# A change to a kernel

A Trainium2 kernel in raw Bass. Each change is traced through the code before it is run; then its result is given, and at the end why.

## The inputs

The reference program's inputs, by name, type and shape:

~~~text
L0_attn_x: float32 [1, 2048, 128]
L0_attn_W1: float32 [256, 128]
L0_attn_b1: float32 [256]
L0_attn_W2: float32 [128, 256]
L0_attn_b2: float32 [128]
L0_attn_Wq: float32 [128, 128]
L0_attn_Wk: float32 [128, 128]
L0_attn_Wv: float32 [128, 128]
L0_attn_Wo: float32 [128, 128]
L0_ffn_w_gate: int32 [384, 128]
L0_ffn_w_up: int32 [384, 128]
L0_ffn_w_down: int32 [128, 384]
L0_c: float32 [1, 128]
L0_wmod: float32 [128, 768]
~~~

## The kernel

This version passes the check below. Parts that the changes do not touch are left out, as marked.

~~~python
from contextlib import ExitStack
import numpy as np
import concourse.bass as bass
from concourse import mybir
F32, BF16, I32 = mybir.dt.float32, mybir.dt.bfloat16, mybir.dt.int32
ALU = mybir.AluOpType
ACT = mybir.ActivationFunctionType
AX = mybir.AxisListType
T, D, H = 2048, 128, 16
DH = D // H
P = 128
NT = T // P
BT = 512
NB = T // BT
TPB = BT // P
GH = 4
NG = H // GH
VW = 2 * DH
PARTS = 3
SHIFT_ROW = 96
HID = 384
NM = HID // P
MH = 2 * D // P
STEPS = NG * NT
EPS, LN_EPS = 1e-6, 1e-5
FFN_SCALE = 1.0 / 127.0
HEADROOM = 48.0
ARENA = 41 * 256
# ... lines 29 to 35 stand in the diff
    def __init__(self, eng, sem, start=0):
        self.eng, self.sem, self.start, self.n = eng, sem, start, 0
    def did(self, ins):
        ins.then_inc(self.sem, 1)
        self.n += 1
    def after(self):
        self.eng.wait_ge(self.sem, self.start + self.n)
def build(nc, x, columns, wmod, fixed, w1t, w2t, w_att, wgt, wut, wdt, out):
    with ExitStack() as ctx:
        def sb(name, shape, dt=F32):
            return ctx.enter_context(nc.sbuf_tensor(name, shape, dt))
        def sem(name):
            return ctx.enter_context(nc.semaphore(name))
        q_scr = nc.dram_tensor("q_scr", (PARTS, D, T), BF16, kind="Internal").ap()
        k_scr = nc.dram_tensor("k_scr", (H, PARTS, DH, T), BF16, kind="Internal").ap()
        shift_scr = nc.dram_tensor("shift_scr", (H, PARTS, T), BF16, kind="Internal").ap()
        w1_sb = sb("w1_sb", [P, MH * P])
        w2_sb = sb("w2_sb", [P, MH, D])
        w_att_sb = sb("w_att_sb", [P, 4, D])
        wk_sb, wv_sb, wq_sb, wo_sb = (w_att_sb[:, i, :] for i in range(4))
        wmod_sb = sb("wmod_sb", [P, 6 * D])
        mod = sb("mod", [P, 6 * D])
        fixed_sb = sb("fixed_sb", [P, P + H])
        ident_sb = fixed_sb[:, 0:P]
        hs_sb = fixed_sb[:, P:P + H]
        ones_bf = sb("ones_bf", [P, T], BF16)
# ... lines 62 to 67 stand in the diff
        mhalf = sb("mhalf", [P, NT])
        wg_f, wu_f = sb("wg_f", [P, HID]), sb("wu_f", [P, HID])
        wd_f = sb("wd_f", [P, NM, D])
        x_tm = sb("x_tm", [P, NT, D])
        K_op = sb("K_op", [P, H, T], BF16)
        Q_op = sb("Q_op", [P, 2 * H * BT], BF16)
        V_op = sb("V_op", [P, NT, H * VW + VW])
        probs = sb("probs", [P, 4, 2 * BT])
        O_sb = sb("O_sb", [P, NG, BT])
        arena = sb("arena", [P, ARENA])
        at = [0]
        def tmp(words, *shape, dt=F32):
            v = arena[:, at[0]:at[0] + words]
            at[0] += words
            assert at[0] <= ARENA
            if dt != F32:
                v = v.bitcast(dt)
            if len(shape) == 2:
                v = v.rearrange("p (a b) -> p a b", a=shape[0])
            return v
        num_T = tmp(BT)
        den_T = tmp(BT)
        over = at[0]
        h_tm = tmp(NT * D, NT, D)
        sp_tm = tmp(NT * D, NT, D)
# ... lines 93 to 110 stand in the diff
        at[0] = over
        rec_T = tmp(BT)
        att_T = tmp(BT)
        junk = tmp(BT)
        x1 = tmp(BT, TPB, D)
        sp1 = tmp(BT, TPB, D)
        sq1 = tmp(BT, TPB, D)
        h2 = tmp(BT, TPB, D)
        h2_T = tmp(BT)
        th = [tmp(BT) for _ in range(NM)]
        gl = [tmp(BT) for _ in range(NM)]
        hid = tmp(NM * BT, NM, BT)
        y = tmp(BT, TPB, D)
        stat = sb("stat", [P, NT, 6])
        mv = sb("mv", [P, NT, 2])
        small = sb("small", [P, 16, NT])
        (rstd, n2, a2, y0, yc, t1, t2, rt, u, ln_u, nmr, dv0, inn, dn, fac, spare) = \
            (small[:, i, :] for i in range(16))
        kmax = sb("kmax", [P, 8])
        ok = sb("ok", [P, 3, NB])
        flag_f = sb("flag_f", [P, 4])
        flag_i = sb("flag_i", [P, 2], I32)
        mx = sb("mx", [P, TPB, H])
        ps = ctx.enter_context(nc.psum_tensor("ps", [P, 8, 512], F32))
        def bank(i):
            return ps[:, i, :]
# ... lines 137 to 143 stand in the diff
        k_stored q_stored v_done kmax_ready bound shift_ready shift_stored K_filled Q_filled Q_loaded ones_ready
        scores exped pv_done o_evac norm wo_ps h2_done h2T_ps h2T_done gate_ps up_ps gate_th
# ... lines 146 to 152 stand in the diff
        o_in = [sem(f"o_in{g}") for g in range(NG)]
        K_loaded = [sem(f"K_loaded{g}") for g in range(NG)]
        def q_slot(s):
            return lambda h: Q_op[:, bass.ds(s * (H * BT) + h * BT, BT)]
        block = ctx.enter_context(nc.Block())
        QUERY_LOADS = PARTS * PARTS + 1
        @block.sync
        def _(sp):
            xt = x.rearrange("(t p) d -> p t d", p=P)
            for b in range(NB):
                sp.dma_start(x_tm[:, TPB * b:TPB * (b + 1), :], xt[:, TPB * b:TPB * (b + 1), :]).then_inc(x_in[b], 16)
            for dst, src in ((fixed_sb[:, :], fixed), (w1_sb[:, :], w1t), (w2_sb[:, :, :], w2t),
                             (w_att_sb[:, :, :], w_att)):
                sp.dma_start(dst, src).then_inc(S["w_in"], 16)
            for dst, src in ((wg_i, wgt), (wu_i, wut), (wd_i, wdt)):
                sp.dma_start(dst, src).then_inc(S["ffn_in"], 16)
# ... lines 169 to 176 stand in the diff
                    sp.dma_start(K_op[PARTS * DH * a:PARTS * DH * (a + 1), GH * g:GH * (g + 1), :], src)\
                        .then_inc(K_loaded[g], 16)
            def load_q(slot, b, loaded):
                q3 = Q_op[:, slot * H * BT:(slot + 1) * H * BT].rearrange("p (h t) -> p h t", h=H)
                tb = slice(b * BT, (b + 1) * BT)
# ... lines 182 to 210 stand in the diff
            def gather(Bk, g):
                sp.wait_ge(S["o_evac"], NG * Bk + g + 1)
                if Bk % NB and g == 0:
                    sp.wait_ge(S["norm"], Bk)
                for j in range(GH):
                    rows = slice(GH * DH * g + DH * j, GH * DH * g + DH * (j + 1))
                    sp.dma_start(num_T[rows, :], O_sb[32 * j:32 * j + DH, g, :]).then_inc(o_in[g], 16)
                    sp.dma_start(den_T[rows, :], O_sb[32 * j + DH:32 * j + 2 * DH, g, :]).then_inc(o_in[g], 16)
            ot = out.rearrange("(t p) d -> p t d", p=P)
            def store(Bk):
                b = Bk % NB
                sp.wait_ge(S["y_ready"], Bk + 1)
                sp.dma_start(ot[:, TPB * b:TPB * (b + 1), :], y).then_inc(S["y_stored"], 16)
            def blocks(p):
                for b in range(NB):
# ... lines 226 to 228 left out
                    if b + 1 < NB:
                        if not p:
                            sp.wait_ge(q_st[b + 1], 16)
                            sp.wait_ge(shift_st[b + 1], 16)
                            sp.wait_ge(S["Q_filled"], 2)
                        sp.wait_ge(S["Q_loaded"], 16 * QUERY_LOADS * (Bk + 1))
# ... lines 235 to 241 stand in the diff
                            store(Bk - 1)
                gather(NB * (p + 1) - 1, NG - 1)
                store(NB * (p + 1) - 1)
                sp.wait_ge(S["y_stored"], 16 * NB * (p + 1))
            blocks(0)
            sp.wait_ge(S["flag_ready"], 1)
            with sp.If(sp.value_load(flag_i[0:1, 0:1], min_val=0, max_val=1)):
                sp.wait_ge(S["max_zero"], 1)
                for b in range(NB):
                    sp.wait_ge(S["max_taken"], NT * GH * b + 1)
# ... lines 252 to 261 stand in the diff
            pool.memset(half[:, :], 0.5).then_inc(S["const_ready"], 1)
            pool.memset(mhalf[:, :], -0.5).then_inc(S["const_ready"], 1)
            pool.memset(V_op[:, :, :], 1.0).then_inc(S["ones_ready"], 1)
            pool.wait_ge(S["const_ready"], 2)
# ... lines 266 to 269 left out
            def fill_k(g):
                hg = slice(GH * g, GH * (g + 1))
                pool.memset(K_op[64:96, hg, :].bitcast(F32), 0.0).then_inc(S["K_filled"], 1)
                pool.wait_ge(S["K_filled"], 2 * g + 1)
                pool.memset(K_op[96:128, hg, :].bitcast(F32), ONE_PAIR).then_inc(S["K_filled"], 1)
                pool.wait_ge(S["K_filled"], 2 * g + 2)
            pool.wait_ge(S["ones_ready"], 1)
# ... lines 277 to 282 stand in the diff
                pool.wait_ge(S["q_lo"], b + 1)
                pool.dma_start(q_scr[:, :, b * BT:(b + 1) * BT].rearrange("a f t -> f a t"), q_parts[b % 2])\
                    .then_inc(q_st[b], 16)
            pool.wait_ge(S["m2_ps"], NB)
            pool.memset(Q_op[64:128, H * BT:2 * H * BT].bitcast(F32), 0.0).then_inc(S["Q_filled"], 1)
# ... lines 288 to 294 stand in the diff
                root(small[:, 3, r4], small[:, 4, r4], mhalf[:, r4], 2 * Bk + 2, "epow_in", "epow_out")
            with pool.Fori(0, NB) as b:
                tail_roots(b)
            pool.wait_ge(S["flag_ready"], 1)
            with pool.If(pool.value_load(flag_i[0:1, 0:1], min_val=0, max_val=1)):
                pool.memset(Q_op[96:128, 0:H * BT].bitcast(F32), 0.0).then_inc(S["max_zero"], 1)
# ... lines 301 to 303 left out
        def _(act):
            act.dma_start(cols[:, 0:6], columns).then_inc(S["c_in"], 16)
            act.dma_start(wmod_sb[:, :], wmod).then_inc(S["wmod_in"], 16)
            act.wait_ge(S["c_in"], 16)
            act.activation(silu_c[:, 0:1], c_c, ACT.Exp, scale=-1.0).then_inc(S["silu_ready"], 1)
            def copy_hT(b):
                act.wait_ge(S["hT_ps"], b + 1)
                act.activation(hT[:, b, :], bank(b % 2), ACT.Identity, bias=mmu_c).then_inc(S["hT_sb"], 1)
            def tanh1(b):
                for m in range(MH):
# ... lines 314 to 323 stand in the diff
            root(rt, spare, 1)
            act.wait_ge(S["stat_ready"], 1)
# ... lines 326 to 336 stand in the diff
            root(dn, inn, 4)
            act.wait_ge(S["ln_in"], 1)
            act.activation(ln_u, u, ACT.Ln).then_inc(S["ln_out"], 1)
# ... lines 340 to 385 stand in the diff
            def block_steps(Bk, tails):
                for j in range(STEPS):
                    for half_ in range(2):
                        u = 2 * j + half_
                        act.wait_ge(S["scores"], Bk * 2 * STEPS + u + 1)
                        act.activation(probs[:, 2 * (j % 2) + half_, :], slot_bank(u % 3), ACT.Exp)\
# ... lines 392 to 397 left out
            def copy_h2(Bk):
                act.wait_ge(S["h2T_ps"], Bk + 1)
                act.activation(h2_T, M_bank, ACT.Identity).then_inc(S["h2T_done"], 1)
            def gate(Bk, m, from_bank):
                act.wait_ge(S["gate_ps"], Bk * NM + m + 1)
                act.activation(th[m], from_bank, ACT.Tanh, scale=0.5).then_inc(S["gate_th"], 1)
            def blocks(p):
# ... lines 405 to 409 left out
                for m in range(NM):
                    gate(last, m, bank(m))
# ... lines 412 to 416 left out
        def _(pe):
            pe.wait_ge(S["mod_ready"], 1)
            pe.wait_ge(S["wmod_in"], 16)
            for i in range(2):
                ins = pe.matmul(bank(6 + i)[:, 0:3 * D], silu_b[:, :], wmod_sb[:, 3 * D * i:3 * D * (i + 1)],
                                start=True, stop=True)
            ins.then_inc(S["pe_mod"], 1)
            pe.wait_ge(S["w_in"], 16 * 4)
            def transposes(src, b, done):
                for t in range(TPB):
                    ins = pe.transpose(bank(b % 2)[:, P * t:P * (t + 1)], src[:, TPB * b + t, :], ident_sb)
                ins.then_inc(S[done], 1)
            def metric_T(b):
                pe.wait_ge(S["h_ready"], b + 1)
                if b >= 2:
                    pe.wait_ge(S["hT_sb"], b - 1)
                transposes(h_tm, b, "hT_ps")
# ... lines 434 to 456 stand in the diff
                if b >= 2:
                    pe.wait_ge(S["vT_sb"], b - 1)
                transposes(sp_tm, b, "vT_ps")
            def k_of(b):
# ... lines 461 to 474 stand in the diff
                ins.then_inc(S["v_ps"], 1)
            def nk(b):
# ... lines 477 to 517 stand in the diff
                g, kt = divmod(j, NT)
                if kt == 0 and start:
                    pe.wait_ge(K_loaded[g], 16 * PARTS)
                queries = q_slot(Bk % 2)
                for half_ in range(2):
# ... lines 523 to 527 left out
                    for i in range(2):
                        h = GH * g + 2 * half_ + i
                        ins = pe.matmul(slot_bank(u % 3)[:, i, :], K_op[:, h, P * kt:P * (kt + 1)], queries(h),
                                        start=True, stop=True)
                    ins.then_inc(S["scores"], 1)
            def product(Bk, j):
# ... lines 534 to 537 left out
                for i in range(GH):
                    h = GH * g + i
                    ins = pe.matmul(O_bank[32 * i:32 * (i + 1), :], V_op[:, kt, VW * h:VW * h + 32],
                                    probs[:, 2 * (j % 2) + i // 2, BT * (i % 2):BT * (i % 2 + 1)],
                                    start=kt == 0, stop=kt == NT - 1, tile_position=(0, 32 * i))
                if kt == NT - 1:
                    ins.then_inc(S["pv_done"], 1)
            def t_wo(Bk):
                pe.wait_ge(S["norm"], Bk + 1)
                for t in range(TPB):
                    ins = pe.matmul(M_bank[:, P * t:P * (t + 1)], att_T[:, P * t:P * (t + 1)], wo_sb,
                                    start=True, stop=True)
                ins.then_inc(S["wo_ps"], 1)
            def t_transpose(Bk):
                pe.wait_ge(S["h2_done"], Bk + 1)
                for t in range(TPB):
                    ins = pe.transpose(M_bank[:, P * t:P * (t + 1)], h2[:, t, :], ident_sb)
                ins.then_inc(S["h2T_ps"], 1)
# ... lines 556 to 564 left out
            def t_down(Bk, to):
                pe.wait_ge(S["glu_done"], Bk * NM + NM)
                for t in range(TPB):
                    for m in range(NM):
                        ins = pe.matmul(to[:, P * t:P * (t + 1)], hid[:, m, P * t:P * (t + 1)], wd_f[:, m, :],
                                        start=m == 0, stop=m == NM - 1)
                ins.then_inc(S["down_ps"], 1)
# ... lines 572 to 587 left out
                        if j == AT_DOWN:
                            t_down(Bk - 1, M_bank)
            def blocks(p):
# ... lines 591 to 596 stand in the diff
                product(last, STEPS - 1)
                t_wo(last)
                t_transpose(last)
                for m in range(NM):
                    t_gate(last, m, bank(m))
                    t_up(last, m, bank(3 + m))
                if p == 0:
                    pe.wait_ge(S["flag_in"], 1)
                    pe.matmul(M_bank[0:1, 0:1], flag_f[:, 0:1], flag_f[:, 1:2], start=True, stop=True)\
                        .then_inc(S["flag_ps"], 1)
# ... lines 607 to 613 stand in the diff
                q_all = q_slot(0)
                with pe.Fori(0, NB) as b:
                    pe.wait_ge(S["max_loaded"], 16 * PARTS * PARTS * (b + 1))
                    for h in range(H):
                        for t in range(TPB):
                            pe.wait_ge(S["max_taken"], b * (H * TPB) + h * TPB + t + 1)
                            for i in range(NB):
                                ins = pe.matmul(bank(i), q_all(h)[:, P * t:P * (t + 1)],
                                                K_op[:, h, BT * i:BT * (i + 1)], start=True, stop=True)
                            ins.then_inc(S["max_scores"], 1)
                    pe.wait_ge(S["max_taken"], (b + 1) * (H * TPB) + 1)
                    for t in range(TPB):
                        ins = pe.transpose(M_bank[0:H, P * t:P * (t + 1)], mx[:, t, :], ident_sb)
                    ins.then_inc(S["max_T"], 1)
                blocks(1)
        @block.vector
        def _(dve):
# ... lines 631 to 633 left out
            def split_shift(c, sf, parts):
                c.after()
                c.did(dve.tensor_copy(parts[:, 0, :], sf))
                c.after()
                c.did(dve.tensor_tensor(sf, sf, parts[:, 0, :], ALU.subtract))
                c.after()
                c.did(dve.tensor_copy(parts[:, 1, :], sf))
                c.after()
                dve.tensor_tensor(parts[:, 2, :], sf, parts[:, 1, :], ALU.subtract).then_inc(S["shift_ready"], 1)
            def newton(dst, rough, a, tmp_):
                vec.did(dve.reciprocal(tmp_, rough))
                vec.after()
                vec.did(dve.scalar_tensor_tensor(tmp_, a, 0.5, tmp_, ALU.mult, ALU.mult))
# ... lines 647 to 652 left out
            for b in range(NB):
# ... lines 654 to 656 left out
                if b == 1:
                    dve.wait_ge(S["silu_ready"], 1)
# ... lines 659 to 662 left out
                    dve.tensor_scalar(silu_b[:, :], ones_bf[:, 0:P], silu_c[:, 0:1], c_c, ALU.mult, ALU.mult)\
                        .then_inc(S["mod_ready"], 1)
# ... lines 665 to 668 left out
            dve.tensor_scalar(spare, mv[:, :, 1], LN_EPS, None, ALU.add).then_inc(S["root_in"], 1)
            dve.wait_ge(S["pe_mod"], 1)
# ... lines 671 to 679 left out
            dve.scalar_tensor_tensor(nmr, mv[:, :, 0], -1.0, rstd, ALU.mult, ALU.mult).then_inc(S["stat_ready"], 1)
# ... lines 681 to 690 left out
            for b in range(NB):
# ... lines 692 to 695 left out
                dve.tensor_tensor(hb, hb, row3(0, TPB), ALU.add).then_inc(S["h_ready"], 1)
# ... lines 697 to 704 left out
            dve.tensor_scalar(a2, n2, 1.0, EPS, ALU.add, ALU.add).then_inc(S["root_in"], 1)
# ... lines 706 to 711 left out
            dve.scalar_tensor_tensor(t2, yc, 1.0, t1, ALU.add, ALU.mult).then_inc(S["root_in"], 1)
            vec.did(dve.tensor_tensor(dv0, y0, yc, ALU.subtract))
            vec.after()
            dve.wait_ge(S["root_in"], 3)
            vec.did(dve.tensor_tensor(t1, dv0, dv0, ALU.mult))
            vec.after()
            vec.did(dve.tensor_tensor(t1, n2, t1, ALU.subtract))
# ... lines 719 to 723 left out
            dve.tensor_tensor(u, yc, rt, ALU.add).then_inc(S["ln_in"], 1)
            dve.wait_ge(S["root_out"], 4)
            newton(dn, dn, inn, t1)
            vec.did(dve.tensor_scalar(t1, dn, EPS, None, ALU.add))
# ... lines 728 to 731 left out
            vec.did(dve.scalar_tensor_tensor(fac, ln_u, 0.001, fac, ALU.max, ALU.mult))
            vec.after()
            vec.did(dve.tensor_tensor(sp_tm[:, :, 0], dv0, fac, ALU.mult))
            for b in range(NB):
                for t in range(TPB * b, TPB * (b + 1)):
                    ins = dve.tensor_scalar(sp_tm[:, t, 1:D], sp_tm[:, t, 1:D], fac[:, t:t + 1], None, ALU.mult)
                    if t % TPB < TPB - 1:
                        vec.did(ins)
                ins.then_inc(S["v_ready"], 1)
            def metric(b):
                dve.wait_ge(S["m2_sb"], b + 1)
                vec.did(dve.tensor_scalar(g_fm[:, b, :], g_fm[:, b, :], 0.1, eta_c, ALU.mult, ALU.add))
                vec.after()
                vec.did(dve.scalar_tensor_tensor(g_fm[:, b, :], g_fm[:, b, :], -1.0, g_fm[:, b, :],
                                                 ALU.mult, ALU.max))
# ... lines 747 to 818 stand in the diff
                    dve.wait_ge(o_in[g], 16 * 2 * GH * Bk)
                dve.tensor_copy(O_sb[:, g, :], O_bank).then_inc(S["o_evac"], 1)
            TAIL_STEPS = 29
            class Tail:
# ... lines 823 to 825 left out
                def normalise(self):
# ... lines 827 to 829 left out
                    c.did(dve.reciprocal(rec_T, den_T))
                    c.did(dve.tensor_scalar(junk, den_T, SUM_FLOOR, None, ALU.is_ge, ALU.min, accum_out=ok[:, 1, 0:1]))
                    c.after()
                    dve.tensor_tensor(att_T, num_T, rec_T, ALU.mult).then_inc(S["norm"], 1)
                    c.did(dve.tensor_scalar(junk, num_T, BIG, None, ALU.is_le, ALU.min, accum_out=ok[:, 1, 1:2]))
                    c.after()
                    c.did(dve.tensor_scalar(junk, num_T, -BIG, None, ALU.is_ge, ALU.min, accum_out=ok[:, 1, 2:3]))
                    c.after()
                    c.did(dve.tensor_tensor(ok[:, 0, 0:3], ok[:, 0, 0:3], ok[:, 1, 0:3], ALU.min))
                def residual(self):
# ... lines 840 to 844 left out
                    c.did(dve.tensor_scalar(flat, M_bank, 0.1, 8.0, ALU.mult, ALU.min))
# ... lines 846 to 848 left out
                    for t in range(TPB):
                        c.did(dve.tensor_tensor_reduce(sq1[:, t, 1:D], sp1[:, t, 1:D], sp1[:, t, 1:D], 1.0, 0.0,
                                                       ALU.mult, ALU.add, var[:, t:t + 1]))
                    c.after()
                    dve.tensor_scalar(arg, var, 1.0, EPS, ALU.add, ALU.add).then_inc(S["epow_in"], 1)
# ... lines 854 to 867 left out
                    dve.tensor_scalar(var, mv[:, r4, 1], LN_EPS, None, ALU.add).then_inc(S["epow_in"], 1)
# ... lines 869 to 875 left out
                    dve.tensor_tensor(h2, h2, row3(3, TPB), ALU.add).then_inc(S["h2_done"], 1)
                def gated(self, m, gates):
                    n = self.Bk * NM + m
                    dve.wait_ge(S["gate_th"], n + 1)
                    dve.scalar_tensor_tensor(gl[m], th[m], 1.0, gates, ALU.add, ALU.mult).then_inc(S["gated"], 1)
                def glu(self, m, ups):
# ... lines 882 to 884 left out
                    dve.tensor_tensor(hid[:, m, :], ups, gl[m], ALU.mult).then_inc(S["glu_done"], 1)
                def result(self, downs):
# ... lines 887 to 892 left out
                    dve.tensor_tensor(y, y, x1, ALU.add).then_inc(S["y_ready"], 1)
                    assert c.n == TAIL_STEPS, c.n
            def blocks(p):
                for g in range(NG - 1):
                    evacuate(NB * p, g)
                if p == 0:
                    for b in range(NB):
                        dve.wait_ge(q_st[b], 16)
                        dve.wait_ge(shift_st[b], 16)
# ... lines 902 to 917 left out
                if p == 0:
                    tail.c.after()
                    dve.tensor_reduce(flag_f[:, 0:1], ok[:, 0, 0:3], AX.X, ALU.min).then_inc(S["flag_in"], 1)
                tail.residual()
                for m in range(NM):
                    tail.gated(m, bank(m))
                    tail.glu(m, bank(3 + m))
# ... lines 925 to 928 left out
                tail.result(bank(6))
# ... lines 930 to 932 left out
            with dve.If(dve.value_load(flag_i[0:1, 0:1], min_val=0, max_val=1)):
                MAX_STEPS = 4
                with dve.Fori(0, NB) as b:
                    for h in range(H):
                        for t in range(TPB):
                            dve.wait_ge(S["max_scores"], b * (H * TPB) + h * TPB + t + 1)
                            dve.tensor_reduce(mx[:, t, h:h + 1], ps[:, 0:NB, :], AX.XY, ALU.max)\
                                .then_inc(S["max_taken"], 1)
# ... lines 941 to 947 stand in the diff
_NAMES = ["x", "columns", "wmod", "fixed", "w1t", "w2t", "w_att", "wgt", "wut", "wdt"]
def kernel(**inputs):
    import concourse.bacc as _bacc
# ... lines 951 to 956 left out
    heads = np.repeat(np.eye(H, dtype=np.float32), DH, axis=0)
    lay = {
        "x": a["L0_attn_x"][0],
        "columns": np.concatenate([a["L0_attn_b1"].reshape(MH, P).T, a["L0_attn_b2"].reshape(D, 1), eta, -mu,
# ... lines 961 to 964 left out
        "w2t": a["L0_attn_W2"].T.reshape(MH, P, D).transpose(1, 0, 2),
# ... lines 966 to 979 left out
~~~

## The check

Each version is built for the chip and then run in the instruction-level simulator with its race detector on. The run must end, and the outputs must be finite and agree with the reference within bounds. A version can fail by a data race, a semaphore race, a deadlock, NaN or inf, wrong values, a read of memory that it has not written, or a refusal by the build. The simulator fills memory that was never written with NaN and refuses most reads of bytes that still belong to an earlier tile.

## Change 1, to the kernel above

~~~diff
--- before.py
+++ after.py
@@ -29,7 +29,7 @@
 SUM_FLOOR = 2.0 ** -86
 BIG = 1.0e38
 AT_WO, AT_TR, AT_GATE, AT_UP, AT_DOWN = 7, 14, (18, 22, 27), (20, 25, 30), 37
-NQ_BANK = (7, 0, 1, 4)
+M1_BANK, M2_BANK, NQ_BANK = ((2, 3), (4, 5), (6, 7), (7, 6)), (6, 7, 6, 7), (2, 3, 4, 5)
 AT_Q = (4, 12, 20)
 ONE_PAIR = float(np.array([0x3F803F80], np.uint32).view(np.float32)[0])
 class Chain:
@@ -62,6 +62,7 @@
         cols = sb("cols", [P, 8])
         b1_c, b2_c, eta_c, mmu_c, c_c, eta_s = cols[:, 0:2], cols[:, 2:3], cols[:, 3:4], cols[:, 4:5], cols[:, 5:6], \
             cols[:, 6:7]
+        hs_bf = sb("hs_bf", [P, H], BF16)
         silu_c = sb("silu_c", [P, 2])
         silu_b = sb("silu_b", [P, P])
         half = sb("half", [P, NT])
@@ -93,18 +94,20 @@
         g_fm = tmp(NB * BT, NB, BT)
         q_parts = [tmp(PARTS * BT // 2, PARTS, BT, dt=BF16) for _ in range(2)]
         shift_f = [O_sb[0:H, b, :] for b in range(NB)]
-        shift_parts = [tmp(PARTS * BT // 2, PARTS, BT, dt=BF16)[0:H, :, :] for _ in range(2)]
+        shift_bf = tmp(NB * BT // 2, NB, BT, dt=BF16)[0:H, :, :]
+        shift_parts = shift_bf[:, 0:PARTS, :]
         vT = h_tm.rearrange("p (b a) d -> p b (a d)", b=NB)
         spare_sp = sp_tm.rearrange("p (b a) d -> p b (a d)", b=NB)
-        qf, rq = spare_sp[:, 0, :], spare_sp[:, 1, :]
-        sqqs = [num_T, den_T]
+        qfs = [spare_sp[:, 0, :], spare_sp[:, 1, :]]
+        rqs = [spare_sp[:, 2, :], spare_sp[:, 3, :]]
+        sqqs = [v[:, BT // 2 * i:BT // 2 * (i + 1)].bitcast(BF16) for v in (num_T, den_T) for i in range(2)]
         second = Q_op[:, H * BT:2 * H * BT].bitcast(F32)
         hT = second[:, 0:NB * BT].rearrange("p (a b) -> p a b", a=NB)
         m1s = second[:, NB * BT:NB * BT + 2 * MH * BT].rearrange("p (a m b) -> p a m b", a=2, m=MH)
         k_parts = [probs[:, i, 0:PARTS * BT // 2].bitcast(BF16).rearrange("p (a b) -> p a b", a=PARTS)
-                   for i in range(2)]
+                   for i in range(2)] + [tmp(PARTS * BT // 2, PARTS, BT, dt=BF16)]
         rks = [probs[:, 2, 0:BT], probs[:, 2, BT:2 * BT]]
-        sqks = [probs[:, 3, 0:BT], probs[:, 3, BT:2 * BT]]
+        sqks = [probs[:, 3, BT // 2 * b:BT // 2 * (b + 1)].bitcast(BF16) for b in range(NB)]
         junk2 = probs[:, 3, BT:2 * BT]
         wg_i, wu_i = wg_f[:, :].bitcast(I32), wu_f[:, :].bitcast(I32)
         wd_i = wd_f[:, :, :].rearrange("p a b -> p (a b)").bitcast(I32)
@@ -137,7 +140,7 @@
         def slot_bank(s):
             return ps[:, 2 * s:2 * s + 2, :]
         O_bank, M_bank = bank(6), bank(7)
-        names = """c_in wmod_in w_in ffn_in const_ready pe_mod mod_ready silu_ready ffn_ready
+        names = """c_in wmod_in w_in hs_ready ffn_in const_ready pe_mod mod_ready silu_ready ffn_ready
         vec root_in root_out stat_ready xn_done ln_in ln_out h_ready v_ready
         hT_ps hT_sb m1_ps m1_sb m2_ps m2_sb vT_ps vT_sb k_ps q_ps v_ps
         k_hi k_res k_mid k_lo q_f q_hi q_res q_mid q_lo k_sq q_sq nk_ps nk_done nq_ps
@@ -146,7 +149,7 @@
         gated glu_done down_ps y_ready y_stored tail epow_in epow_out flag_in flag_ps flag_ready
         max_loaded shift_saved max_zero max_scores max_taken max_T""".split()
         S = {n: sem(n) for n in names}
-        k_st = [[sem(f"k_st{i}{n}") for n in range(PARTS)] for i in range(2)]
+        k_st = [[sem(f"k_st{i}{n}") for n in range(PARTS)] for i in range(3)]
         q_st = [sem(f"q_st{b}") for b in range(NB)]
         shift_st = [sem(f"shift_st{b}") for b in range(NB)]
         x_in = [sem(f"x_in{b}") for b in range(NB)]
@@ -169,8 +172,8 @@
             def store_k(b):
                 for n, part in enumerate(("k_hi", "k_mid", "k_lo")):
                     sp.wait_ge(S[part], b + 1)
-                    sp.dma_start(k_scr[:, n, :, b * BT:(b + 1) * BT], k_parts[b % 2][:, n, :])\
-                        .then_inc(k_st[b % 2][n], 16)
+                    sp.dma_start(k_scr[:, n, :, b * BT:(b + 1) * BT], k_parts[b % 3][:, n, :])\
+                        .then_inc(k_st[b % 3][n], 16)
             def load_k(g):
                 src = k_scr[GH * g:GH * (g + 1), :, :, :].rearrange("h a i t -> (a i) h t")
                 for a in range(PARTS):
@@ -182,29 +185,27 @@
                 for s in range(PARTS * PARTS):
                     src = q_scr[s // PARTS, :, tb].rearrange("(h i) t -> i h t", i=DH)
                     sp.dma_start(q3[DH * s:DH * (s + 1), :, :], src).then_inc(loaded, 16)
-            def load_shift(slot, b, loaded):
+            def load_shift(slot, b, loaded, parts):
                 q3 = Q_op[:, slot * H * BT:(slot + 1) * H * BT].rearrange("p (h t) -> p h t", h=H)
                 tb = slice(b * BT, (b + 1) * BT)
-                sp.dma_start(q3[SHIFT_ROW:SHIFT_ROW + PARTS, :, :],
-                             shift_scr[:, :, tb].rearrange("h a t -> a h t")).then_inc(loaded, 16)
-            store_k(0)
+                sp.dma_start(q3[SHIFT_ROW:SHIFT_ROW + parts, :, :],
+                             shift_scr[:, 0:parts, tb].rearrange("h a t -> a h t")).then_inc(loaded, 16)
+            for b in range(NB):
+                store_k(b)
+            sp.wait_ge(S["K_filled"], 2)
+            for i in range(3):
+                for n in range(PARTS):
+                    sp.wait_ge(k_st[i][n], 16 * len(range(i, NB, 3)))
+            load_k(0)
             sp.wait_ge(S["q_lo"], 1)
             sp.dma_start(q_scr[:, :, 0:BT].rearrange("a f t -> f a t"), q_parts[0]).then_inc(q_st[0], 16)
-            store_k(1)
             sp.wait_ge(q_st[0], 16)
             sp.wait_ge(S["Q_filled"], 1)
             load_q(0, 0, S["Q_loaded"])
-            for b in range(2, NB):
-                store_k(b)
-            for i in range(2):
-                for n in range(PARTS):
-                    sp.wait_ge(k_st[i][n], 16 * NB // 2)
-            sp.wait_ge(S["K_filled"], 2)
-            load_k(0)
             sp.wait_ge(S["shift_ready"], 1)
-            sp.dma_start(shift_scr[:, :, 0:BT], shift_parts[0]).then_inc(shift_st[0], 16)
+            sp.dma_start(shift_scr[:, 0, 0:BT], shift_bf[:, 0, :]).then_inc(shift_st[0], 16)
             sp.wait_ge(shift_st[0], 16)
-            load_shift(0, 0, S["Q_loaded"])
+            load_shift(0, 0, S["Q_loaded"], 1)
             for g in range(1, NG):
                 sp.wait_ge(S["K_filled"], 2 * (g + 1))
                 load_k(g)
@@ -235,7 +236,7 @@
                         if Bk:
                             sp.wait_ge(S["scores"], 2 * STEPS * Bk)
                         load_q((b + 1) % 2, b + 1, S["Q_loaded"])
-                        load_shift((b + 1) % 2, b + 1, S["Q_loaded"])
+                        load_shift((b + 1) % 2, b + 1, S["Q_loaded"], PARTS if p else 1)
                     for g in range(NG - 1):
                         gather(Bk, g)
                         if b and g == 1:
@@ -252,10 +253,10 @@
                     load_q(0, b, S["max_loaded"])
                     sp.wait_ge(S["max_loaded"], 16 * PARTS * PARTS * (b + 1))
                     sp.wait_ge(S["shift_ready"], NB + b + 1)
-                    sp.dma_start(shift_scr[:, :, b * BT:(b + 1) * BT], shift_parts[0]).then_inc(S["shift_saved"], 16)
+                    sp.dma_start(shift_scr[:, :, b * BT:(b + 1) * BT], shift_parts).then_inc(S["shift_saved"], 16)
                     sp.wait_ge(S["shift_saved"], 16 * (b + 1))
                 load_q(0, 0, S["Q_loaded"])
-                load_shift(0, 0, S["Q_loaded"])
+                load_shift(0, 0, S["Q_loaded"], PARTS)
                 blocks(1)
         @block.gpsimd
         def _(pool):
@@ -277,6 +278,9 @@
             fill_k(0)
             pool.memset(Q_op[64:128, 0:H * BT].bitcast(F32), 0.0).then_inc(S["Q_filled"], 1)
             pool.wait_ge(S["Q_filled"], 1)
+            pool.wait_ge(S["w_in"], 16 * 4)
+            pool.tensor_copy(hs_bf[:, :], hs_sb).then_inc(S["hs_ready"], 1)
+            pool.wait_ge(S["hs_ready"], 1)
             for g in range(1, NG):
                 fill_k(g)
             for b in range(1, NB):
@@ -288,7 +292,7 @@
             pool.wait_ge(S["Q_filled"], 2)
             for b in range(1, NB):
                 pool.wait_ge(S["shift_ready"], b + 1)
-                pool.dma_start(shift_scr[:, :, b * BT:(b + 1) * BT], shift_parts[b % 2]).then_inc(shift_st[b], 16)
+                pool.dma_start(shift_scr[:, 0, b * BT:(b + 1) * BT], shift_bf[:, b, :]).then_inc(shift_st[b], 16)
             def tail_roots(Bk):
                 r4 = slice(0, TPB)
                 root(small[:, 1, r4], small[:, 2, r4], half[:, r4], 2 * Bk + 1, "epow_in", "epow_out")
@@ -314,10 +318,10 @@
                     act.wait_ge(S["m1_ps"], MH * b + m + 1)
                     if b >= 2:
                         act.wait_ge(S["m2_ps"], b - 1)
-                    act.activation(m1s[:, b % 2, m, :], bank(2 + m), ACT.Tanh, bias=b1_c[:, m:m + 1]).then_inc(S["m1_sb"], 1)
+                    act.activation(m1s[:, b % 2, m, :], bank(M1_BANK[b][m]), ACT.Tanh, bias=b1_c[:, m:m + 1]).then_inc(S["m1_sb"], 1)
             def tanh2(b):
                 act.wait_ge(S["m2_ps"], b + 1)
-                act.activation(g_fm[:, b, :], bank(4 + b % 2), ACT.Tanh, bias=b2_c).then_inc(S["m2_sb"], 1)
+                act.activation(g_fm[:, b, :], bank(M2_BANK[b]), ACT.Tanh, bias=b2_c).then_inc(S["m2_sb"], 1)
             def root(dst, src, n):
                 act.wait_ge(S["root_in"], n)
                 act.activation(dst, src, ACT.Sqrt).then_inc(S["root_out"], 1)
@@ -326,11 +330,7 @@
             for t in range(NT):
                 act.activation(h_tm[:, t, :], x_tm[:, t, :], ACT.Identity, scale=rstd[:, t:t + 1],
                                bias=nmr[:, t:t + 1]).then_inc(S["xn_done"], 1)
-            copy_hT(0)
-            copy_hT(1)
-            tanh1(0)
-            tanh2(0)
-            for b in range(2, NB):
+            for b in range(NB):
                 copy_hT(b)
             root(y0, a2, 2)
             root(rt, t2, 3)
@@ -340,46 +340,56 @@
             def copy_vT(b):
                 act.wait_ge(S["vT_ps"], b + 1)
                 act.activation(vT[:, b, :], bank(b % 2), ACT.Identity).then_inc(S["vT_sb"], 1)
-            def k_split(b):
-                i = b % 2
+            def k_split1(b):
                 act.wait_ge(S["k_ps"], b + 1)
-                if b >= 2:
+                if b == 3:
                     for n in range(PARTS):
-                        act.wait_ge(k_st[i][n], 16)
-                    act.wait_ge(S["nk_ps"], b - 1)
-                act.activation(k_parts[i][:, 0, :], bank(2 + i), ACT.Identity).then_inc(S["k_hi"], 1)
-                act.activation(sqks[i], bank(2 + i), ACT.Square).then_inc(S["k_sq"], 1)
+                        act.wait_ge(k_st[0][n], 16)
+                act.activation(k_parts[b % 3][:, 0, :], bank(2 + b % 2), ACT.Identity).then_inc(S["k_hi"], 1)
+                act.activation(sqks[b], bank(2 + b % 2), ACT.Square).then_inc(S["k_sq"], 1)
+            def k_split2(b):
                 act.wait_ge(S["k_res"], b + 1)
-                act.activation(k_parts[i][:, 1, :], rks[i], ACT.Identity).then_inc(S["k_mid"], 1)
-            def q_split(b):
+                act.activation(k_parts[b % 3][:, 1, :], rks[b % 2], ACT.Identity).then_inc(S["k_mid"], 1)
+            def q_split1(b):
                 act.wait_ge(S["q_f"], b + 1)
                 if b >= 2:
                     act.wait_ge(q_st[b - 2], 16)
-                    act.wait_ge(S["nq_ps"], b - 1)
-                act.activation(q_parts[b % 2][:, 0, :], qf, ACT.Identity).then_inc(S["q_hi"], 1)
-                act.activation(sqqs[b % 2], qf, ACT.Square).then_inc(S["q_sq"], 1)
+                act.activation(q_parts[b % 2][:, 0, :], qfs[b % 2], ACT.Identity).then_inc(S["q_hi"], 1)
+                act.activation(sqqs[b], qfs[b % 2], ACT.Square).then_inc(S["q_sq"], 1)
+            def q_split2(b):
                 act.wait_ge(S["q_res"], b + 1)
-                act.activation(q_parts[b % 2][:, 1, :], rq, ACT.Identity).then_inc(S["q_mid"], 1)
+                act.activation(q_parts[b % 2][:, 1, :], rqs[b % 2], ACT.Identity).then_inc(S["q_mid"], 1)
             def bound(b):
                 act.wait_ge(S["nq_ps"], b + 1)
                 act.wait_ge(S["kmax_ready"], 1)
                 act.activation(shift_f[b], bank(NQ_BANK[b])[0:H, :], ACT.Sqrt, scale=kmax[0:H, NB:NB + 1])\
                     .then_inc(S["bound"], 1)
+            tanh1(0)
+            tanh1(1)
+            tanh2(0)
             copy_vT(0)
-            for b in range(NB):
-                if b + 1 < NB:
-                    copy_vT(b + 1)
-                k_split(b)
-                if b == 0:
-                    q_split(0)
-            tanh1(1)
             tanh2(1)
+            copy_vT(1)
+            k_split1(0)
+            copy_vT(2)
+            k_split2(0)
+            k_split1(1)
+            tanh1(2)
+            k_split2(1)
+            copy_vT(3)
+            k_split1(2)
+            tanh2(2)
+            k_split2(2)
+            k_split1(3)
+            tanh1(3)
+            k_split2(3)
+            q_split1(0)
+            tanh2(3)
+            q_split2(0)
             bound(0)
-            for b in range(2, NB):
-                tanh1(b)
-                tanh2(b)
-                q_split(b - 1)
-            q_split(NB - 1)
+            for b in range(1, NB):
+                q_split1(b)
+                q_split2(b)
             for b in range(1, NB):
                 bound(b)
             act.wait_ge(S["q_lo"], NB)
@@ -434,23 +444,22 @@
             def metric(b):
                 pe.wait_ge(S["hT_sb"], b + 1)
                 for m in range(MH):
-                    if b:
-                        pe.wait_ge(S["m1_sb"], MH * (b - 1) + m + 1)
-                    pe.matmul(bank(2 + m), w1_sb[:, P * m:P * (m + 1)], hT[:, b, :], start=True, stop=True)\
+                    if b == 2:
+                        pe.wait_ge(S["m2_sb"], m + 1)
+                    if b == 3:
+                        pe.wait_ge(*((S["m1_sb"], MH * b) if m == 0 else (S["m2_sb"], b)))
+                    pe.matmul(bank(M1_BANK[b][m]), w1_sb[:, P * m:P * (m + 1)], hT[:, b, :], start=True, stop=True)\
                         .then_inc(S["m1_ps"], 1)
             def metric2(b):
                 pe.wait_ge(S["m1_sb"], MH * (b + 1))
-                if b >= 2:
-                    pe.wait_ge(S["m2_sb"], b - 1)
                 for m in range(MH):
-                    ins = pe.matmul(bank(4 + b % 2), w2_sb[:, m, :], m1s[:, b % 2, m, :], start=m == 0, stop=m == MH - 1)
+                    ins = pe.matmul(bank(M2_BANK[b]), w2_sb[:, m, :], m1s[:, b % 2, m, :],
+                                    start=m == 0, stop=m == MH - 1)
                 ins.then_inc(S["m2_ps"], 1)
-            metric_T(0)
-            metric_T(1)
+            for b in range(NB):
+                metric_T(b)
             metric(0)
-            metric2(0)
-            for b in range(2, NB):
-                metric_T(b)
+            metric(1)
             def v_T(b):
                 pe.wait_ge(S["v_ready"], b + 1)
                 pe.wait_ge(S["hT_sb"], NB)
@@ -461,14 +470,10 @@
                 pe.wait_ge(S["vT_sb"], b + 1)
                 if b >= 2:
                     pe.wait_ge(S["k_res"], b - 1)
-                else:
-                    pe.wait_ge(S["m1_sb"], MH)
                 pe.matmul(bank(2 + b % 2), wk_sb, vT[:, b, :], start=True, stop=True).then_inc(S["k_ps"], 1)
             def v_of(b):
                 if b >= 2:
                     pe.wait_ge(S["v_done"], b - 1)
-                else:
-                    pe.wait_ge(S["m2_sb"], 1)
                 for t in range(TPB):
                     ins = pe.matmul(bank(4 + b % 2)[:, P * t:P * (t + 1)], vT[:, b, P * t:P * (t + 1)], wv_sb,
                                     start=True, stop=True)
@@ -477,41 +482,42 @@
                 pe.wait_ge(S["k_sq"], b + 1)
                 if b:
                     pe.wait_ge(S["nk_done"], b)
-                pe.matmul(bank(6)[0:H, :], hs_sb, sqks[b % 2], start=True, stop=True).then_inc(S["nk_ps"], 1)
+                pe.matmul(bank(0)[0:H, :], hs_bf[:, :], sqks[b], start=True, stop=True).then_inc(S["nk_ps"], 1)
             def q_of(b):
-                if b == 1:
-                    pe.wait_ge(S["nk_done"], NB)
-                if b >= 2:
+                if b:
                     pe.wait_ge(S["q_f"], b)
-                pe.matmul(bank(6 if b else 7), wq_sb, vT[:, b, :], start=True, stop=True).then_inc(S["q_ps"], 1)
+                pe.matmul(bank(1), wq_sb, vT[:, b, :], start=True, stop=True).then_inc(S["q_ps"], 1)
             def nq(b):
                 pe.wait_ge(S["q_sq"], b + 1)
-                if NQ_BANK[b] == 4:
-                    pe.wait_ge(S["m2_sb"], NB)
-                pe.matmul(bank(NQ_BANK[b])[0:H, :], hs_sb, sqqs[b % 2], start=True, stop=True).then_inc(S["nq_ps"], 1)
+                pe.matmul(bank(NQ_BANK[b])[0:H, :], hs_bf[:, :], sqqs[b], start=True, stop=True).then_inc(S["nq_ps"], 1)
+            metric2(0)
             v_T(0)
+            metric2(1)
+            v_T(1)
+            k_of(0)
+            v_of(0)
+            k_of(1)
+            v_of(1)
+            v_T(2)
+            metric(2)
+            v_T(3)
+            k_of(2)
+            v_of(2)
+            metric2(2)
+            k_of(3)
+            v_of(3)
+            pe.wait_ge(S["vT_sb"], NB)
+            pe.wait_ge(S["hs_ready"], 1)
+            q_of(0)
             for b in range(NB):
-                if b + 1 < NB:
-                    v_T(b + 1)
-                k_of(b)
-                v_of(b)
-                if b == 0:
-                    q_of(0)
-                else:
-                    nk(b - 1)
-                if b == 1:
-                    nq(0)
-            nk(NB - 1)
-            pe.wait_ge(S["vT_sb"], NB)
+                nk(b)
+            metric(3)
             pe.wait_ge(S["k_res"], NB)
             pe.wait_ge(S["v_done"], NB)
+            nq(0)
+            metric2(3)
             for b in range(1, NB):
-                metric(b)
-                metric2(b)
-                if b >= 2:
-                    q_of(b - 1)
-            q_of(NB - 1)
-            for b in range(1, NB):
+                q_of(b)
                 nq(b)
             def score(Bk, j):
                 start = isinstance(Bk, int) and Bk == 0
@@ -591,6 +597,8 @@
                 first, last = NB * p, NB * (p + 1) - 1
                 pe.wait_ge(S["Q_loaded"], 16 * QUERY_LOADS * (first + 1))
                 block_steps(first, False)
+                if p == 0:
+                    pe.wait_ge(S["ffn_ready"], 3)
                 with pe.Fori(first + 1, last + 1) as Bk:
                     pe.wait_ge(S["Q_loaded"], 16 * QUERY_LOADS * (Bk + 1))
                     block_steps(Bk, True)
@@ -607,7 +615,6 @@
                 t_down(last, bank(6))
             for done in ("vT_sb", "k_res", "v_done", "nk_done", "q_f", "bound"):
                 pe.wait_ge(S[done], NB)
-            pe.wait_ge(S["ffn_ready"], 3)
             blocks(0)
             pe.wait_ge(S["flag_ready"], 1)
             with pe.If(pe.value_load(flag_i[0:1, 0:1], min_val=0, max_val=1)):
@@ -747,72 +754,85 @@
                 vec.after()
             def queries(b):
                 dve.wait_ge(S["q_ps"], b + 1)
-                if b:
-                    dve.wait_ge(S["q_sq"], b)
-                    dve.wait_ge(S["q_res"], b)
-                dve.scalar_tensor_tensor(qf, bank(6 if b else 7), eta_s, g_fm[:, b, :], ALU.mult, ALU.mult)\
+                if b >= 2:
+                    dve.wait_ge(S["q_sq"], b - 1)
+                    dve.wait_ge(S["q_res"], b - 1)
+                dve.scalar_tensor_tensor(qfs[b % 2], bank(1), eta_s, g_fm[:, b, :], ALU.mult, ALU.mult)\
                     .then_inc(S["q_f"], 1)
+            def queries_rest(b):
                 dve.wait_ge(S["q_hi"], b + 1)
-                if b:
-                    dve.wait_ge(S["q_mid"], b)
+                if b >= 2:
+                    dve.wait_ge(S["q_mid"], b - 1)
+                    dve.wait_ge(S["q_lo"], b - 1)
                 dve.wait_ge(S["q_f"], b + 1)
-                dve.tensor_tensor(rq, qf, q_parts[b % 2][:, 0, :], ALU.subtract).then_inc(S["q_res"], 1)
+                dve.tensor_tensor(rqs[b % 2], qfs[b % 2], q_parts[b % 2][:, 0, :], ALU.subtract)\
+                    .then_inc(S["q_res"], 1)
             def queries_low(b):
                 dve.wait_ge(S["q_mid"], b + 1)
-                dve.tensor_tensor(q_parts[b % 2][:, 2, :], rq, q_parts[b % 2][:, 1, :], ALU.subtract)\
+                dve.wait_ge(S["q_res"], b + 1)
+                dve.tensor_tensor(q_parts[b % 2][:, 2, :], rqs[b % 2], q_parts[b % 2][:, 1, :], ALU.subtract)\
                     .then_inc(S["q_lo"], 1)
             def k_max(b):
                 dve.wait_ge(S["nk_ps"], b + 1)
-                dve.tensor_reduce(kmax[0:H, b:b + 1], bank(6)[0:H, :], AX.X, ALU.max).then_inc(S["nk_done"], 1)
+                dve.tensor_reduce(kmax[0:H, b:b + 1], bank(0)[0:H, :], AX.X, ALU.max).then_inc(S["nk_done"], 1)
             def shift(b):
                 dve.wait_ge(S["bound"], b + 1)
-                vec.did(dve.tensor_scalar(shift_f[b], shift_f[b], -1.0 - 1e-5, HEADROOM, ALU.mult, ALU.add))
-                if b >= 2:
-                    dve.wait_ge(shift_st[b - 2], 16)
-                split_shift(vec, shift_f[b], shift_parts[b % 2])
+                dve.tensor_scalar(shift_bf[:, b, :], shift_f[b], -1.0 - 2.0 ** -7, HEADROOM, ALU.mult, ALU.add)\
+                    .then_inc(S["shift_ready"], 1)
             vec.did(dve.tensor_scalar(eta_s, eta_c, DH ** -0.5, None, ALU.mult))
-            metric(0)
-            dve.wait_ge(S["ones_ready"], 1)
-            for b in range(NB):
-                i = b % 2
+            def k_rest(b):
                 dve.wait_ge(S["k_sq"], b + 1)
                 if b >= 2:
                     dve.wait_ge(S["k_mid"], b - 1)
                     dve.wait_ge(S["k_lo"], b - 1)
-                dve.tensor_tensor(rks[i], bank(2 + i), k_parts[i][:, 0, :], ALU.subtract).then_inc(S["k_res"], 1)
+                dve.tensor_tensor(rks[b % 2], bank(2 + b % 2), k_parts[b % 3][:, 0, :], ALU.subtract)\
+                    .then_inc(S["k_res"], 1)
+            def k_low(b):
+                dve.wait_ge(S["k_mid"], b + 1)
+                dve.wait_ge(S["k_res"], b + 1)
+                dve.tensor_tensor(k_parts[b % 3][:, 2, :], rks[b % 2], k_parts[b % 3][:, 1, :], ALU.subtract)\
+                    .then_inc(S["k_lo"], 1)
+            def values(b):
                 dve.wait_ge(S["v_ps"], b + 1)
                 for t in range(TPB):
                     ins = dve.tensor_copy(
                         V_op[:, TPB * b + t, 0:H * VW].rearrange("p (h w) -> p h w", h=H)[:, :, 0:DH],
-                        bank(4 + i)[:, P * t:P * (t + 1)].rearrange("p (h i) -> p h i", h=H))
+                        bank(4 + b % 2)[:, P * t:P * (t + 1)].rearrange("p (h i) -> p h i", h=H))
                     if t < TPB - 1:
                         vec.did(ins)
                 ins.then_inc(S["v_done"], 1)
-                dve.wait_ge(S["k_mid"], b + 1)
-                dve.wait_ge(S["k_res"], b + 1)
-                dve.tensor_tensor(k_parts[i][:, 2, :], rks[i], k_parts[i][:, 1, :], ALU.subtract)\
-                    .then_inc(S["k_lo"], 1)
-                if b == 0:
-                    queries(0)
-                    queries_low(0)
-                else:
-                    k_max(b - 1)
-            k_max(NB - 1)
+            dve.wait_ge(S["ones_ready"], 1)
+            for b in range(NB):
+                k_rest(b)
+                values(b)
+                k_low(b)
+                if b < 3:
+                    metric(b)
+            queries(0)
+            k_max(0)
+            queries_rest(0)
+            k_max(1)
+            queries_low(0)
+            for b in range(2, NB):
+                k_max(b)
             dve.wait_ge(S["nk_done"], NB)
             dve.tensor_reduce(kmax[0:H, NB:NB + 1], kmax[0:H, 0:NB], AX.X, ALU.max).then_inc(S["kmax_ready"], 1)
+            queries(1)
+            queries_rest(1)
+            shift(0)
+            metric(3)
+            queries_low(1)
+            for b in range(2, NB):
+                queries(b)
+                queries_rest(b)
+                queries_low(b)
+            for b in range(1, NB):
+                shift(b)
             dve.wait_ge(S["ffn_in"], 16 * 3)
-            vec.after()
-            shift(0)
-            for b in range(1, NB):
-                metric(b)
-                queries(b)
-                queries_low(b)
             dve.tensor_scalar(wg_f[:, :], wg_i, FFN_SCALE, None, ALU.mult).then_inc(S["ffn_ready"], 1)
             dve.tensor_scalar(wu_f[:, :], wu_i, FFN_SCALE, None, ALU.mult).then_inc(S["ffn_ready"], 1)
             dve.tensor_scalar(wd_f[:, :, :].rearrange("p a b -> p (a b)"), wd_i, FFN_SCALE, 0.5, ALU.mult, ALU.mult)\
                 .then_inc(S["ffn_ready"], 1)
-            for b in range(1, NB):
-                shift(b)
             def evacuate(Bk, g):
                 dve.wait_ge(S["pv_done"], Bk * NG + g + 1)
                 if not (isinstance(Bk, int) and Bk == 0):
@@ -941,7 +961,7 @@
                     c = Chain(dve, S["vec"], b * MAX_STEPS + vec.n)
                     dve.wait_ge(S["max_T"], b + 1)
                     c.did(dve.tensor_scalar(shift_f[0], M_bank[0:H, :], -1.0, None, ALU.mult))
-                    split_shift(c, shift_f[0], shift_parts[0])
+                    split_shift(c, shift_f[0], shift_parts)
                     assert c.n == MAX_STEPS
                     dve.wait_ge(S["shift_saved"], 16 * (b + 1))
                 blocks(1)
~~~

### Trace

**Step 1. The hunks in order.**
- Constants: `M1_BANK`, `M2_BANK` and a new `NQ_BANK` place the metric and norm matmuls over banks 2 to 7.
- New SBUF tensor `hs_bf`.
- Arena: `shift_bf`, a third `k_parts`, two `qfs`, two `rqs` and bf16 `sqqs`; in `probs`, bf16 `sqks`.
- Semaphores: `hs_ready` added, `k_st` has three slots.
- Sync: all `store_k` first, then `load_k(0)`; the first pass stores and loads one shift row.
- Gpsimd: copies `hs_sb` to `hs_bf`; shift stores use `shift_bf[:, b, :]`.
- Scalar: metric, key and query pieces in a new interleave.
- Tensor: the same pieces reordered; `nk` moves to bank 0, `q_of` to bank 1; the `ffn_ready` wait moves.
- Vector: `k_rest`, `values`, `k_low`, `metric`, `k_max` and `queries*` reordered; first-pass shift is one instruction.

**Step 2. Does the arena fit?** In words: num_T and den_T 1024; h_tm 2048 gives 3072; sp_tm gives 5120; g_fm gives 7168; q_parts 1536 gives 8704; shift_bf 4·512/2 = 1024 gives 9728; the third k_parts 768 gives 10496. `ARENA` is 41·256 = 10496, so `assert at[0] <= ARENA` holds with nothing to spare. The tail overlay ends at 10240.

**Step 3. Are the new operands legal and written first?** `hs_bf` is written by `pool.tensor_copy(hs_bf[:, :], hs_sb)` after `w_in` reaches 64, SBUF to SBUF, and the PE waits for `hs_ready`. `nk` and `nq` then have bf16 on both sides. `sqks[b]` is 256 words of `probs[:, 3]`, viewed as 512 bf16 values. Four of them fill the 1024 words.

**Step 4. Third key slot.** Can block 3 overwrite `k_parts[0]` while block 0 is being stored? `act.wait_ge(k_st[0][n], 16)` for all three n precedes its first write. DVE's part-2 write follows `k_mid` 4, which follows those waits. The final sync waits are 32, 16, 16, matching `len(range(i, NB, 3))`. The stores for block 3 come after `k_hi` 4, so no other increment can meet the wait for 16.

**Step 5. The single shift row.** Rows 97 and 98 of both query slots are zero from gpsimd's memset of rows 64 to 127, and `load_shift(..., 1)` writes only row 96. In the second pass all three rows are loaded. The widened factor 1 + 2^-7 leaves room for the bf16 rounding of squares and shift. No fault there.

**Step 6. PSUM reuse up to `q_of(0)`.** Banks 2, 3: `k_of(0)` and `k_of(1)` follow `metric2(0)`, which waits for `m1_sb` 2. Banks 4, 5: `v_of` follows `metric2(1)`, which waits for `m1_sb` 4. Banks 6, 7: `metric(2)` waits for `m2_sb` 1, then 2, and `metric2(2)` into bank 6 waits for `m1_sb` 6. Banks 0, 1: `pe.wait_ge(S["vT_sb"], NB)` precedes `q_of(0)` and `nk(0)`. The reads of the modulation in banks 6, 7 are among the lines left out.

**Step 7. Do the three engine queues make progress?** The Trainium skill (PSUM page) states that ScalarE and VectorE queues are strict FIFO and that matmuls start and complete in program order, so a wait blocks everything behind it.
First trips: ACT does `tanh1(0)`, `tanh1(1)` (`m1_ps` 1 to 4 are there), `tanh2(0)`, `copy_vT(0)`, `tanh2(1)`, `copy_vT(1)`. PE passes `metric2(0)`, `v_T(0)`, `metric2(1)`, `v_T(1)`, `k_of(0)`, `v_of(0)`, `k_of(1)`, `v_of(1)`, `v_T(2)`. DVE does `k_rest(0)`, `values(0)`, then `k_low(0)` once `k_split2(0)` raises `k_mid` to 1, then `metric(0)`.

**Step 8. Middle trips.** PE `metric(2)` raises `m1_ps` to 6, so `tanh1(2)` runs and `m1_sb` becomes 6. `k_split2(1)` needs `k_res` 2, which DVE gives after `metric(0)`. `copy_vT(3)` needs `v_T(3)`, which waits only for `vT_sb` 2. `k_of(2)` needs `k_res` 1. `k_split1(2)`, `tanh2(2)` and `k_split2(2)` proceed: `metric2(2)` follows `v_of(2)`, whose wait is `v_done` 1, and `k_res` 3 follows DVE's `metric(1)`.

**Step 9. Last trip.** ACT's printed order is `k_split1(3)`, `tanh1(3)`, `k_split2(3)`. `k_split1(3)` completes: `k_of(3)` needs `vT_sb` 4 and `k_res` 2, both present, and `k_st[0]` comes from stores already fed. `k_sq` reaches 4.
ACT then stands at `act.wait_ge(S["m1_ps"], MH * b + m + 1)` with MH = 2, b = 3, m = 0, a wait for 7. `m1_ps` is 6. The seventh increment comes only from `metric(3)`.
On PE, `metric(3)` stands after `for b in range(NB): nk(b)`. `nk(0)` runs. `nk(1)` executes `pe.wait_ge(S["nk_done"], b)` with b = 1.
Who gives `nk_done` 1? Only `k_max(0)`, on DVE. DVE calls it after the whole loop `k_rest(b)`, `values(b)`, `k_low(b)`, and after `queries(0)`.

**Step 10. Can DVE leave its loop?** In trip b = 3, `k_rest(3)` passes on `k_sq` 4 and `values(3)` on `v_ps` 4. `k_low(3)` waits `dve.wait_ge(S["k_mid"], b + 1)`, that is 4. `k_mid` is incremented only in `k_split2`, and the fourth is `k_split2(3)`, behind `tanh1(3)` on ACT.
The ring is closed: ACT waits for `m1_ps` 7 from PE; PE waits for `nk_done` 1 from DVE; DVE waits for `k_mid` 4 from ACT. No other printed line raises any of the three, and sync and gpsimd raise none of them. No timing changes this.

**Step 11. Remaining places.** `qfs` are guarded by `q_sq` and `q_res` at b − 1, `rqs` by `q_mid` and `q_lo` at b − 1. `queries(0)` overwrites `sp_tm` only after `q_ps` 1, behind all four `v_T`. The moved `ffn_ready` wait still precedes the first use of the weights, since tails start with block 1. Nothing here fails sooner.

**Step 12. Weighing.** No race or refusal was found on the way to the last key block. The three-engine ring in steps 9 and 10 holds on every schedule, before any score is computed. The forecast is that the run stops in a deadlock, with ACT at `tanh1(3)`, PE at `nk(1)` and DVE at `k_low(3)`.

Verdict before the run: it deadlocks (chance of passing: 2 in 100).

### Result

The version deadlocked.

~~~text
DeadlockException: Deadlock detected!
simulate(): machine quiescent with 7 timeline(s) still parked — deadlock:
  Core 0: DVE waits for ACT, ACT waits for PE, PE waits for DVE.
  The program has branches, so an instruction said to be still to come may never run.
  Core 0: DVE is stuck at I-7086 (EventSemaphore, just before kernel.py:793): k_mid (Sem132) is 3 and must be >= 4. ACT I-793 (Activation, kernel.py:352) would add 1, but comes 4 instructions after I-787, where ACT is stuck.
  Core 0: ACT is stuck at I-787 (EventSemaphore, just before kernel.py:321): m1_ps (Sem121) is 6 and must be >= 7. PE I-2573 (Matmult, kernel.py:451) would add 1, but comes 6 instructions after I-2564, where PE is stuck; 1 more instruction would add to it.
  Core 0: PE is stuck at I-2564 (Matmult, kernel.py:485): nk_done (Sem142) is 0 and must be >= 1. DVE I-7091 (TensorReduce, kernel.py:777) would add 1, but comes 3 instructions after I-7086, where DVE is stuck; 3 more instructions would add to it.
  Core 0: PL is stuck at I-630 (DMACopy, kernel.py:288): q_lo (Sem138) is 0 and must be >= 2. DVE I-7099 (TensorTensor, kernel.py:773) would add 1, but comes 8 instructions after I-7086, where DVE is stuck; 3 more instructions would add to it.
  Core 0: SP is stuck at I-84 (DMACopy, kernel.py:175): k_mid (Sem132) is 3 and must be >= 4. ACT I-793 (Activation, kernel.py:352) would add 1, but comes 4 instructions after I-787, where ACT is stuck.
~~~

## Trying a fix

Steps 9 and 10 found this ring: k_mid 3 of 4 is DVE's wait, m1_ps 6 of 7 ACT's, nk_done 0 of 1 PE's. `tanh2(3)` before `q_split2(0)` hides another, since `queries_low(0)` precedes `k_max(2)`. Both tanh pieces must follow `q_split2(0)`.

~~~diff
--- before.py
+++ after.py
@@ -382,9 +382,9 @@
             k_split2(2)
             k_split1(3)
-            tanh1(3)
             k_split2(3)
             q_split1(0)
+            q_split2(0)
+            tanh1(3)
             tanh2(3)
-            q_split2(0)
             bound(0)
             for b in range(1, NB):
~~~

ACT now gives `k_mid` 4, `q_hi` 1 and `q_mid` 1 without needing `metric(3)`. DVE can finish `k_low(3)`, `queries_low(0)` and all `k_max`, so PE leaves the `nk` loop and feeds `tanh1(3)`, then `tanh2(3)`. Both still precede `bound(0)` and DVE's `metric(3)`. No count, bank or space total changes. The remaining risk is a race or a numerical fault later in the change, which the deadlock hid. Chance of passing: 85 in 100.

The patched version passed the check.

The run confirms that the new ACT order leaves neither ring; no chip run was made. The patch cures the fault. It gives up the places of `tanh1(3)` and `tanh2(3)` ahead of `k_split2(3)` and `q_split2(0)`. "Both tanh pieces must follow `q_split2(0)`" holds while the orders of PE and DVE stay as they are. By the code, PE's `metric(3)` ahead of `nk(1)` would break the first ring with `tanh1(3)` left in place, but not the second, which runs through `metric2(3)`; no run tested that variant.

## Why change 1 failed

The rule comes from the code and the PSUM page: the ScalarE and VectorE queues are strict FIFO and matmuls start in program order, so a wait blocks the work behind it.

In the kernel before the change, ACT had no `tanh1` between a block's `k_hi` and `k_mid`, and `k_max(b - 1)` ran inside DVE's loop.

The second ring, which no run showed by itself, has the same rule. In the failing order `tanh2(3)` waits for `metric2(3)`, which stands behind `nk(3)`. That waits for `k_max(2)`, behind `queries_low(0)`, which needs `q_split2(0)`, behind `tanh2(3)`.

A chip would hang too: the Trainium skill (Debugging Trainium Hangs) names unsatisfiable semaphore waits as a cause. No chip run was made.

The trace in hindsight. The forecast of the trace was right, and by the real cause: steps 9 and 10 name the three stuck places and the awaited values.

Step 8 is false where it says that `v_T(3)` "waits only for `vT_sb` 2": `v_T` also waits for `v_ready` 4 and `hT_sb` 4. Both were already met, so the outcome stands.

Recounted and correct are the 10496 words of arena, the overlay's 10240, and the `k_st` waits of 32, 16, 16.

Step 6 left the modulation reads of banks 6 and 7 open as left-out lines. The deadlock did not settle them; the patched version passed the race detector with the same bank plan. The trace did not see the second ring, through `queries_low(0)` and `tanh2(3)`; the patched version is free of it.

To carry over. When work on several in-order engines is re-interleaved, write down for each wait the instruction that satisfies it and everything ahead of that instruction on its own queue, and look for a ring across the engines. After one ring is broken, continue the walk, since a second can stand behind it.
